# A change to a kernel

A Trainium2 kernel in raw Bass. Each change is traced through the code before it is run; then its result is given, and at the end why.

## The inputs

From the reference program:

~~~python
kernel_name = 'mk_vit_tower_d1_tok_img256_a38d9d'
~~~

The reference program's inputs, by name, type and shape:

~~~text
x: float32 [2, 1, 4096, 256]
L0_tok_d_gamma_batched: float32 [4096, 4096]
L0_tok_Wq: float32 [256, 256]
L0_tok_bq: float32 [256]
L0_tok_Wk: float32 [256, 256]
L0_tok_bk: float32 [256]
L0_tok_Wv: float32 [256, 256]
L0_tok_bv: float32 [256]
L0_tok_Wo: float32 [256, 256]
L0_tok_bo: float32 [256]
L0_tok_prelu_a: float32 []
L0_attn_gamma: float32 [256]
L0_attn_beta: float32 [256]
L0_attn_Wq: float32 [256, 256]
L0_attn_Wk: float32 [256, 256]
L0_attn_Wv: float32 [256, 256]
L0_attn_Wg: float32 [256, 256]
L0_attn_bg: float32 [256]
L0_attn_Wo: float32 [256, 256]
L0_attn_bo: float32 [256]
L0_ffn_attention_mask: float32 [8, 1, 1, 4096]
L0_ffn_wr: float32 [256, 1]
L0_ffn_br: float32 [1]
L0_ffn_w1: float32 [256, 1024]
L0_ffn_b1: float32 [1024]
L0_ffn_w2: float32 [1024, 256]
L0_ffn_b2: float32 [256]
~~~

## The kernel

This version passes the check below. Parts that the changes do not touch are left out, as marked.

~~~python
from contextlib import ExitStack
import concourse.bass as bass
from concourse import mybir
P = 128
CH = 512
TPC = CH // P
GT = 2
RG = 4
RP = 4
EPS = 1e-5
HEADS = 8
F32 = mybir.dt.float32
# ... lines 13 to 20 left out
class Program:
    def __init__(self, nc, ctx, ins, out, batches, tokens, width, heads, hidden):
        self.nc, self.ctx, self.ins, self.out = nc, ctx, ins, out
        self.B, self.T, self.D, self.H, self.F = batches, tokens, width, heads, hidden
        self.KD = width // P
        self.NC = tokens // CH
        self.ST = tokens // P
        self.NG = self.ST // GT
        self.used = {}
    def stand_alone(self, eng):
        eng.sem_inc(self.sem("went_on"), 1)
    def sem(self, name):
        if name not in self.used:
            self.used[name] = self.ctx.enter_context(self.nc.semaphore(name))
        return self.used[name]
def early(c, n):
    return isinstance(c, int) and c < n
def past(eng, sem, n):
    if not early(n, 1):
        eng.wait_ge(sem, n)
def sb(nc, ctx, name, shape, dt=F32):
# ... lines 42 to 53 stand in the diff
        qk_loaded, vo_loaded, loaded, made, rows, prod, kept, hi_ok, lo_ok = (
            pr.sem("w_" + n) for n in ("qk_loaded", "vo_loaded", "loaded", "consts", "rows", "products", "kept",
                                       "hi", "lo"))
        n_loads = 3 * 2 + 1 + 4
        x_ld, x_hi_ok, x_lo_ok = pr.sem("xp_ld0"), pr.sem("xp_hi"), pr.sem("xp_lo")
        x32 = query_tiles(work, KD)[0]
        block = pr.block
        @block.sync
        def _(sp):
# ... lines 63 to 65 left out
            sp.dma_start(x32, ins["xT"][0, 0]).then_inc(x_ld, 16)
            with nc.allow_non_contiguous_dma(reason="bias columns, once"):
# ... lines 68 to 70 left out
                sp.dma_start(W["bo_col"][:, :], ins["tok_bo"].rearrange("(k p) -> p k", p=P)).then_inc(loaded, 16)
            sp.dma_start(W["gamma"][:, :], ins["attn_gamma"].partition_broadcast(P)).then_inc(loaded, 16)
            sp.dma_start(W["beta"][:, :], ins["attn_beta"].partition_broadcast(P)).then_inc(loaded, 16)
            sp.dma_start(W["attn_bo"][:, :], ins["attn_bo"].partition_broadcast(P)).then_inc(loaded, 16)
            sp.dma_start(W["prelu"][:, :], ins["tok_prelu_a"].partition_broadcast(P)).then_inc(loaded, 16)
        @block.gpsimd
        def _(pool):
            nc.gpsimd.memset(ident[:, :], 0.0).then_inc(made, 1)
            nc.gpsimd.memset(ones[:, :], 1.0).then_inc(made, 1)
            pool.wait_ge(made, 2)
            nc.gpsimd.affine_select(out=ident[:, :], in_=ident[:, :], compare_op=ALU.not_equal, fill=1.0,
                                    base=0, pattern=[[-1, P]], channel_multiplier=1).then_inc(made, 1)
        @block.vector
        def _(dve):
# ... lines 85 to 87 left out
            dve.wait_ge(hi_ok, 1)
            nc.vector.tensor_tensor(W["a_lo"][:, :, :], a_f[:, :, :], W["a_hi"][:, :, :].bitcast(F32),
                                    ALU.subtract).then_inc(lo_ok, 1)
            dve.wait_ge(x_hi_ok, 1)
            nc.vector.tensor_tensor(W["x_lo"][:, 0], x32, W["x_hi"][:, 0].bitcast(F32), ALU.subtract).then_inc(x_lo_ok, 1)
            dve.wait_ge(loaded, 16 * n_loads)
            dve.wait_ge(made, 3)
            for k in range(KD):
                nc.vector.tensor_scalar(bq_rows[:, k, :], ones[:, :], bq2[:, k, 0:1], None,
                                        ALU.mult).then_inc(rows, 1)
                nc.vector.tensor_scalar(bv_rows[:, k, :], ones[:, :], bv2[:, k, 0:1], None,
                                        ALU.mult).then_inc(rows, 1)
            dve.wait_ge(prod, KD + 1)
            nc.vector.tensor_copy(W["bk_col"][:, :], pb[:, 0:2 * KD:2]).then_inc(kept, 1)
            for j in range(KD):
                nc.vector.tensor_copy(vo_f[:, j, :], pv[j][:, 0:D + 2]).then_inc(kept, 1)
            nc.vector.tensor_copy(W["v_bias"][:, :], pr_[:, 0:D + 2]).then_inc(kept, 1)
            dve.wait_ge(hi_ok, 2)
            nc.vector.tensor_tensor(W["vo_lo"][:, :, :], vo_f[:, :, :], W["vo_hi"][:, :, :].bitcast(F32),
# ... lines 107 to 114 stand in the diff
            nc.scalar.activation(W["x_hi"][:, 0], x32, ACT.Copy).then_inc(x_hi_ok, 1)
            act.wait_ge(kept, 2 * KD + 1)
            nc.scalar.activation(W["vo_hi"][:, :, :], vo_f[:, :, :], ACT.Copy).then_inc(hi_ok, 1)
        @block.tensor
        def _(pe):
# ... lines 120 to 142 left out
            for k in range(KD):
                last = pe.matmul(pr_[:, D:D + 2], bq_rows[:, k, :], bk2[:, k, :], start=False,
                                 stop=k == KD - 1, skip_group_check=True)
            last.then_inc(prod, 1)
def gram_view(work, D):
# ... lines 148 to 159 stand in the diff
        d_col = sb(nc, ctx, "d_col", [P, ST])
        gate = sb(nc, ctx, "gate", [P, RG, GT, CH])
        p32 = work[:, 0:RP * CH].rearrange("p (i t) -> p i t", i=RP)
        h_sb = work[:, RP * CH:RP * CH + TPC * D].rearrange("p (j d) -> p j d", j=TPC)
        x32 = query_tiles(work, KD)
# ... lines 165 to 177 stand in the diff
        S, Y, TR = pr.banks[0:2], pr.banks[2:4], pr.banks[4:8]
# ... lines 179 to 192 stand in the diff
        w_lo = pr.sem("w_lo")
        block = pr.block
        END = pr.B * NC
# ... lines 196 to 218 left out
        def _(sp):
            def load_x(b, c, sem, h=0):
                sp.dma_start(x32[h], ins["xT"][b, c]).then_inc(sem, 16)
# ... lines 222 to 259 left out
            def load_mn(c, h, last):
                if early(c, 1):
                    sp.wait_ge(mul_done, END * ST - 2 * GT)
                elif early(c, 2):
                    sp.wait_ge(mul_done, END * ST)
                if last:
                    for _, *what in stores[0:2]:
                        store(END - 1, pr.B - 1, NC - 1, *what)
                    sp.wait_ge(st_mn, 16 * END)
                past(sp, g_lo_ok, c - 1)
                for s in range(2):
                    sp.dma_start(gate[:, 2 * h + s, :, :], scratch["mn"][s, c].rearrange("p j d -> p (j d)")).then_inc(
                        gate_ld[2 * h + s], 16)
            sp.wait_ge(st_mn, 16 * (END - 1))
            gram_chunks(sp, lambda c, h: load_mn(c, h, is_last(c)))
        @block.scalar
        def _(act):
            def split_x(half, tile, sem_ld, loads, sem_hi):
# ... lines 278 to 291 stand in the diff
                for m in range(KD):
                    nc.scalar.activation(mnT_sb[:, m, :], TR[2 + m][:, :], ACT.Copy).then_inc(mnT_ok, 1)
            for b in range(pr.B):
                def project(c, J, h):
                    if is_last(c):
                        split_x(0, 0, xm_ld, b * NC + 1, xm_hi)
                    else:
                        act.wait_ge(xp_ld[1 - h], (J + 1 - (1 - h)) * 8 + 16)
                        nc.scalar.activation(x_hi[:, 1 - h], x32[1 - h], ACT.Copy).then_inc(xp_hi, 1)
                    for m in range(KD):
                        past(act, k_lo_ok, J * 2 + m - 3)
                        act.wait_ge(kp, J * 2 + m + 1)
                        nc.scalar.activation(p32[:, 2 * h + m, :], KP[m][:, :], ACT.Identity,
                                             bias=W["bk_col"][:, m:m + 1]).then_inc(k_evac, 1)
                    for m in range(KD):
                        act.wait_ge(k_evac, J * 2 + m + 1)
                        nc.scalar.activation(kt_hi[:, m, bass.ds(c * CH, CH)], p32[:, 2 * h + m, :],
                                             ACT.Copy).then_inc(k_hi_ok, 1)
                    for j in range(TPC):
                        act.wait_ge(v_evac, J * TPC + j + 1)
                        nc.scalar.activation(v_hi[:, c * TPC + j, :], vf[:, j, 0:D], ACT.Copy).then_inc(v_hi_ok, 1)
                chunks(act, b, project)
                def attend(c, M, h):
                    for i in range(ST):
                        if i == 1 and not early(c, 1):
                            keep_y(M - 1)
                        act.wait_ge(mul_done, M * ST + i + 1)
                        past(act, ret_done, M * ST + i - 1)
# ... lines 320 to 330 stand in the diff
                            keep_y(M)
                chunks(act, b, attend)
            def gram(c, h):
                act.wait_ge(gate_ld[2 * h], END * (NG // RG) * 16 + (c - h) * 8 + 16)
                act.wait_ge(gate_ld[2 * h + 1], END * (NG // RG) * 16 + (c - h) * 8 + 16)
                past(act, g_done, c - 1)
# ... lines 337 to 344 stand in the diff
        @block.vector
        def _(dve):
            def split_x(half, sem_hi, sem_lo, J, tile=0):
# ... lines 348 to 364 stand in the diff
                        dve.wait_ge(neg_ok, Q * 2 + i + 1)
                        nc.vector.scalar_tensor_tensor(h_sb[:, 2 * i:2 * i + 2, :], TR[i][:, :], 0.0,
                                                       mn_sb[:, 2 * i:2 * i + 2, :], ALU.max, ALU.add).then_inc(h_ok, 1)
            def moments(Q, part):
                for j in (2 * part, 2 * part + 1):
                    dve.wait_ge(h_ok, Q * 2 + part + 1)
                    nc.vector.bn_stats(stats[:, j, :], h_sb[:, j, :]).then_inc(stats_ok, 1)
                for j in (2 * part, 2 * part + 1):
                    dve.wait_ge(stats_ok, Q * TPC + j + 1)
                    pr.stand_alone(dve)
                    nc.vector.bn_aggr(mv[:, j, :], stats[:, j, :]).then_inc(mv_ok, 1)
            def norm(Q, part):
                dve.wait_ge(rstd_ok, Q + 1)
# ... lines 378 to 386 stand in the diff
                        dve.wait_ge(k_hi_ok, J * 2 + m + 1)
                        nc.vector.tensor_tensor(kt_lo[:, m, bass.ds(c * CH, CH)], p32[:, 2 * h + m, :],
                                                kt_hi[:, m, bass.ds(c * CH, CH)].bitcast(F32),
                                                ALU.subtract).then_inc(k_lo_ok, 1)
                    if is_last(c):
                        split_x(1 - h, xm_hi, xm_lo, b * NC)
                    else:
                        split_x(1 - h, xp_hi, xp_lo, J + 1, 1 - h)
                    for j in range(TPC):
                        past(dve, v_lo_ok, J * TPC + j - 3)
                        dve.wait_ge(vp, J * TPC + j + 1)
                        nc.vector.tensor_tensor(vf[:, j, :], VP[j][:, 0:D + 2], W["v_bias"][:, :],
                                                ALU.add).then_inc(v_evac, 1)
# ... lines 400 to 405 left out
                def attend(c, M, h):
                    def low(i):
                        dve.wait_ge(hi_done, M * ST + i + 1)
                        nc.vector.tensor_tensor(p_lo[:, i % 2, :], p32[:, i % RP, :], p_hi[:, i % 2, :].bitcast(F32),
                                                ALU.subtract).then_inc(lo_done, 1)
                    for i in range(ST):
# ... lines 412 to 414 left out
                        dve.wait_ge(scores, M * ST + i + 1)
                        if j == 0:
                            dve.wait_ge(gate_ld[g % RG], (M * (NG // RG) + g // RG + 1) * 16)
                        past(dve, lo_done, M * ST + i - RP + 1)
                        nc.vector.scalar_tensor_tensor(p32[:, i % RP, :], S[i % 2][:, :], d_col[:, i:i + 1],
# ... lines 420 to 426 stand in the diff
                            split_x(1 - h, xm_hi, xm_lo, M + 1)
                        if not early(M, 1):
# ... lines 429 to 455 stand in the diff
            nc.gpsimd.memset(power[:, :], -0.5).then_inc(power_ok, 1)
            def scale(Q):
                pool.wait_ge(mv_ok, (Q + 1) * TPC)
                pr.stand_alone(pool)
                nc.gpsimd.tensor_scalar(spread[:, :], mv[:, :, 1], 1.0 + EPS, EPS * EPS, ALU.mult,
                                        ALU.add).then_inc(spread_ok, 1)
                pool.wait_ge(spread_ok, Q + 1)
                pool.wait_ge(power_ok, 1)
                nc.gpsimd.tensor_tensor(rstd[:, :], spread[:, :], power[:, :], ALU.pow).then_inc(rstd_ok, 1)
                pool.wait_ge(z_ok, (Q + 1) * TPC)
                for j in range(TPC):
                    nc.gpsimd.tensor_tensor(mn_sb[:, j, :], mn_sb[:, j, :], W["gamma"][:, :],
                                            ALU.mult).then_inc(scaled, 1)
                for j in range(TPC):
                    pool.wait_ge(scaled, Q * TPC + j + 1)
                    nc.gpsimd.tensor_tensor(mn_sb[:, j, :], mn_sb[:, j, :], W["beta"][:, :], ALU.add).then_inc(mn_ok, 1)
                for j in range(TPC):
                    nc.gpsimd.tensor_tensor(h_sb[:, j, :], h_sb[:, j, :], W["attn_bo"][:, :], ALU.add).then_inc(hb_ok, 1)
            for b in range(pr.B):
                def project(c, J, h):
                    for j in range(TPC):
# ... lines 477 to 480 left out
                        nc.gpsimd.tensor_tensor(v_lo[:, c * TPC + j, :], vf[:, j, 0:D],
                                                v_hi[:, c * TPC + j, :].bitcast(F32), ALU.subtract).then_inc(v_lo_ok, 1)
                chunks(pool, b, project)
                def attend(c, M, h):
                    if not early(M, 1):
                        scale(M - 1)
                chunks(pool, b, attend)
# ... lines 488 to 513 stand in the diff
                    for m in range(KD):
                        past(pe, k_evac, J * 2 + m - 1)
                        cols = slice(m * P, (m + 1) * P)
                        n = 0
                        for k in range(KD):
                            for w, x in split_products(W["a_hi"][:, k, cols], W["a_lo"][:, k, cols],
                                                       x_hi[:, h, k, :], x_lo[:, h, k, :]):
# ... lines 521 to 600 left out
def start_mix(pr, W2, heads_in, M, scratch, last_mnT):
    nc, ins, D, KD, END = pr.nc, pr.ins, pr.D, pr.KD, pr.B * pr.NC
    (ld, made, whi, wlo, m_ld, hi_ok, lo_ok, vv, gg) = (pr.sem(n) for n in (
        "hw_ld", "hw_made", "hw_hi", "hw_lo", "mx_m_ld", "mx_hi_ok", "mx_lo_ok", "mx_vv", "mx_gg"))
# ... lines 605 to 608 left out
        sp.wait_ge(pr.sem("ret_done"), END * pr.ST)
# ... lines 610 to 619 left out
        sp.wait_ge(pr.sem("mnT_ok"), END * 2)
# ... lines 621 to 625 left out
        pool.wait_ge(pr.sem("ret_done"), END * pr.ST)
# ... lines 627 to 652 left out
        pe.wait_ge(pr.sem("h_ok"), END * 2)
        pe.wait_ge(pr.sem("mnT_ok"), END * 2)
        values_and_gates(pr, pe, W2, M, 0, 0)
def values_and_gates(pr, pe, W2, M, h, j, gates_free=()):
    cols = slice(j * P, (j + 1) * P)
    vv, gg = pr.sem("mx_vv"), pr.sem("mx_gg")
    for w, bank, sem, b in (("v", M["V"][1], vv, 1), ("v", M["V"][0], vv, 0), ("g", M["GB"][0], gg, 0),
                            ("g", M["GB"][1], gg, 1)):
# ... lines 661 to 669 left out
def head_weights(pr, W2, heads_in, grams, banks):
    nc, D, KD, B = pr.nc, pr.D, pr.KD, pr.B
# ... lines 672 to 677 left out
    ld, made, kept, tp, prod_ok, col_ok, cols_sb, att_ok, step, exp_ok = (pr.sem(n) for n in (
# ... lines 679 to 733 left out
def mix(pr, W2, M, OP, ahead, late, scratch, base, router, mlp_raw, W3):
    nc, ins, D, KD, NC = pr.nc, pr.ins, pr.D, pr.KD, pr.NC
    with ExitStack() as ctx:
# ... lines 737 to 739 left out
        x_first = ahead.x_first = h_in[:, 0, 0]
# ... lines 741 to 801 left out
        def _(act):
            def split(c, h):
                act.wait_ge(m_ld, (c + 1) * 32)
                nc.scalar.activation(m_hi[:, h], m32[:, :, :, :], ACT.Copy).then_inc(hi_ok, 1)
            def norm(c, h, s):
                past(act, st_x[s][h], (c - h) * 8 + 1)
                act.wait_ge(sh_ok, c * 2 + s + 1)
                for j in range(TPC):
                    nc.scalar.activation(xn[:, h, s, j, :], base[:, s, c * TPC + j, :], ACT.Identity,
                                         bias=shift[:, s, j:j + 1], scale=rstd[:, s, j:j + 1]).then_inc(xn_ok[s], 1)
            def blend(c, j):
# ... lines 813 to 819 left out
                for s in range(2):
                    act.wait_ge(gg, n + s + 1)
                    nc.scalar.activation(g_sb[:, s, :], GB[s][:, :], ACT.Sigmoid,
                                         bias=W2["bg_col"][:, j:j + 1]).then_inc(g_ok, 1)
            def high(c, h, j):
                past(act, op, (c - 1) * 4)
                for s in range(2):
                    act.wait_ge(og_ok, c * 4 + 2 * j + s + 1)
                    nc.scalar.activation(og_hi[:, h, s, j, :], og32[:, s, :], ACT.Copy).then_inc(ogh_ok, 1)
            def step(c, h):
                if within(c):
                    blend(c, 0)
                if within(c, -1):
                    split(c + 1, 1 - h)
# ... lines 834 to 840 stand in the diff
                    norm(NC - 2, 0, 1)
                    act.wait_ge(ogl_ok, 4 * NC)
                    ahead.act_split_turned()
# ... lines 844 to 859 left out
        def _(dve):
            def mixed(c, j):
                for s in range(2):
# ... lines 863 to 865 left out
                    nc.vector.scalar_tensor_tensor(o32[:, s, :], V[0][:, :], W2["att"][:, s, 0, j:j + 1], t1[:, s, :],
                                                   ALU.mult, ALU.add).then_inc(o_ok, 1)
# ... lines 868 to 872 left out
            def moments(c, h, s):
                dve.wait_ge(h_ld[h], (c - h) * 16 + 32)
                past(dve, xn_ok[s], c * TPC)
                for i in range(2):
                    dve.wait_ge(op, c * 4 + 2 * s + i + 1)
                    nc.vector.tensor_tensor(base[:, s, bass.ds(c * TPC + 2 * i, 2), :], OP[s][i][:, :],
                                            h_in[:, h, s, 2 * i:2 * i + 2, :], ALU.add).then_inc(h2_ok, 1)
# ... lines 880 to 883 left out
                for j in range(TPC):
                    dve.wait_ge(st_ok, c * 8 + 4 * s + j + 1)
                    pr.stand_alone(dve)
                    nc.vector.bn_aggr(mv[:, s, j, :], stats[:, s, j, :]).then_inc(mv_ok, 1)
# ... lines 888 to 898 left out
            def step(c, h):
# ... lines 900 to 902 left out
                    low(c - 1, 1 - h, 1)
                if within(c):
                    mixed(c, 0)
# ... lines 906 to 912 stand in the diff
                if within(c, 1):
                    moments(c - 1, 1 - h, 0)
                if within(c):
                    low(c, h, 0)
                if isinstance(c, int) and c == NC:
                    ahead.dve_split_turned()
# ... lines 919 to 930 left out
        def _(pool):
# ... lines 932 to 934 left out
            made = pr.sem("mw_made")
            nc.gpsimd.memset(power[:, :, :], -0.5).then_inc(power_ok, 1)
            nc.gpsimd.memset(W3["ones"][:, :], 1.0).then_inc(made, 1)
            pool.wait_ge(made, 1)
            nc.gpsimd.affine_select(out=W3["before"][:, :], in_=W3["ones"][:, :], compare_op=ALU.is_gt, fill=0.0,
                                    base=0, pattern=[[1, P]], channel_multiplier=-1).then_inc(made, 1)
            nc.gpsimd.iota(W3["index"][:, :], pattern=[[1, PIV]], base=1, channel_multiplier=0).then_inc(made, 1)
# ... lines 942 to 982 left out
        def _(pe):
# ... lines 984 to 997 left out
            def step(c, h):
                if within(c) and not early(c, 1):
                    pe.wait_ge(lo_ok, c + 1)
                    past(pe, o_ok, c * 4)
# ... lines 1002 to 1005 left out
                    pe.wait_ge(o_ok, c * 4 + 2)
                    values_and_gates(pr, pe, W2, M, h, 1, (c * 4 + 1, c * 4 + 2))
                if within(c, 1):
# ... lines 1009 to 1044 stand in the diff
        act.wait_ge(self.turned, u + 1)
        for k in range(self.pr.KD):
            act.activation(self.x_hi[h][:, k, :], self.TR[k][:, :], ACT.Copy).then_inc(self.hi_ok, 1)
    def dve_split_turned(self, u=0, h=0):
        dve = self.pr.nc.vector
        for k in range(self.pr.KD):
            dve.wait_ge(self.hi_ok, u * self.pr.KD + k + 1)
            dve.tensor_tensor(self.x_lo[h][:, k, :], self.TR[k][:, :], self.x_hi[h][:, k, :].bitcast(F32),
                              ALU.subtract).then_inc(self.lo_ok, 1)
def mlp(pr, W2, W3, ahead, act_halves, scratch, base, router, work):
    nc, ins, D, KD, NC, ST, F, B = pr.nc, pr.ins, pr.D, pr.KD, pr.NC, pr.ST, pr.F, pr.B
# ... lines 1056 to 1062 stand in the diff
        out_sb = work[:, 0:2 * TPC * D].rearrange("p (h j d) -> p h j d", h=2, j=TPC)
        act32 = work[:, 2 * TPC * D:2 * TPC * D + 2 * CH].rearrange("p (i t) -> p i t", i=2)
        x32 = work[:, 3 * TPC * D:4 * TPC * D].rearrange("p (j d) -> p j d", j=TPC)
        a_hi, a_lo = act_halves
        y = sb(nc, ctx, "y", [P, B * ST, D])
        ahead.x_hi.append(sb(nc, ctx, "fx_hi1", [P, KD, CH], F32R))
        ahead.x_lo.append(sb(nc, ctx, "fx_lo1", [P, KD, CH], F32R))
# ... lines 1070 to 1073 left out
        equal_b, earlier_b = (sb(nc, ctx, n, [P, B, ST], BF16) for n in ("equal_b", "earlier_b"))
        pivots, counts = sb(nc, ctx, "pivots", [P, B, PIV]), sb(nc, ctx, "counts", [P, B * PIV], BF16)
        passed = sb(nc, ctx, "passed", [P, B, PIV, ST], BF16)
        found, digit, need = sb(nc, ctx, "found", [P, B]), sb(nc, ctx, "dig", [P, B]), sb(nc, ctx, "need", [P, B])
# ... lines 1078 to 1086 stand in the diff
        block = pr.block
        x_all = scratch["xn"].rearrange("b c p j d -> (b c) p j d")
        out_all = pr.out.rearrange("b (c j p) d -> (b c) p j d", p=P, j=TPC)
# ... lines 1090 to 1100 left out
        def last(u):
            return isinstance(u, int) and u == NU - 1
# ... lines 1103 to 1109 left out
        def _(sp):
            def load(u):
                sp.dma_start(x32, x_all[u]).then_inc(x_ld, 16)
            def store(k, h):
                sp.wait_ge(out_ok, (k + 1) * TPC)
                sp.dma_start(out_all[k], out_sb[:, h]).then_inc(st_out[h], 16)
            def store_last():
                for j in (0, 2):
                    sp.wait_ge(out_ok, (NU - 1) * TPC + j + 2)
# ... lines 1119 to 1129 stand in the diff
                    for sem in st_x:
                        sp.wait_ge(sem, 8 * NC + 1)
                    sp.wait_ge(pr.sem("mx_w_kept"), NC + 1)
# ... lines 1133 to 1142 left out
        def _(pool):
            def step(u, h):
                pool.wait_ge(x_ld, (u + 1) * 16)
                x = ahead.x_first if early(u, 1) else x32
                nc.gpsimd.tensor_tensor(all_base[:, bass.ds(u * TPC, TPC), :], all_base[:, bass.ds(u * TPC, TPC), :],
                                        x, ALU.add).then_inc(base_ok, 1)
            chunks(pool, step)
        @block.scalar
        def _(act):
            def step(u, h):
                for j in range(FT):
                    act.wait_ge(h1, u * FT + j + 1)
                    past(act, al_ok, u * FT + j - 1)
                    nc.scalar.activation(act32[:, j % 2, :], HB[j % 2][:, :], ACT.Gelu_apprx_tanh,
                                         bias=W3["b1"][:, j:j + 1]).then_inc(gelu_ok, 1)
                    past(act, y_done, u * FT + j - 1)
                    act.wait_ge(gelu_ok, u * FT + j + 1)
# ... lines 1160 to 1167 stand in the diff
                            for sem in st_x:
                                act.wait_ge(sem, 8 * NC + 1)
                        ahead.act_split_turned(u + 1, 1 - h)
            chunks(act, step)
        @block.vector
        def _(dve):
            links = [0]
            def link(ins):
                links[0] += 1
                ins.then_inc(chain, 1)
                dve.wait_ge(chain, links[0])
# ... lines 1179 to 1233 left out
            def keep_y(u):
                dve.wait_ge(y_done, (u + 1) * FT)
                for i in range(2):
                    nc.vector.tensor_tensor(y[:, bass.ds(u * TPC + 2 * i, 2), :], YB[i][:, :], W3["b2"][:, :, :],
                                            ALU.add).then_inc(y_kept, 1)
            def give(k, h):
                past(dve, st_out[h], (k - h) * 8)
                dve.wait_ge(base_ok, k + 1)
                for j in range(TPC):
                    dve.wait_ge(y_kept, k * 2 + j // 2 + 1)
                    nc.vector.scalar_tensor_tensor(out_sb[:, h, j, :], y[:, k * TPC + j, :],
                                                   all_pick[:, bass.ds(k * TPC + j, 1)], all_base[:, k * TPC + j, :],
                                                   ALU.mult, ALU.add).then_inc(out_ok, 1)
            def step(u, h):
                for j in range(FT):
                    dve.wait_ge(ah_ok, u * FT + j + 1)
                    nc.vector.tensor_tensor(a_lo[:, j % 2, :], act32[:, j % 2, :], a_hi[:, j % 2, :].bitcast(F32),
                                            ALU.subtract).then_inc(al_ok, 1)
                    if j == 0 and not early(u, 1):
                        if early(u, 2):
                            dve.wait_ge(b2_ld, 32)
                        keep_y(u - 1)
                    if early(u, 1) and 1 <= j <= 4:
                        ahead.route_last(j - 1)
                    if early(u, 1) and j == 6:
                        dve.wait_ge(pr.sem("mx_w_kept"), NC + 1)
# ... lines 1260 to 1267 stand in the diff
                        for k, kh in given(u, h)[j // 5:j // 5 + 1]:
                            give(k, kh)
                    if early(u, SEARCH) and not early(u, 1):
# ... lines 1271 to 1286 left out
        def _(pe):
            def second(u, j):
                pe.wait_ge(al_ok, u * FT + j + 1)
# ... lines 1290 to 1301 left out
                mm.then_inc(y_done, 1)
            def step(u, h):
                pe.wait_ge(lo_ok, (u + 1) * KD)
                for j in range(FT):
# ... lines 1306 to 1308 left out
                    for k in range(KD):
                        for w, x in split_products(W3["w1_hi"][:, k, cols], W3["w1_lo"][:, k, cols],
                                                   ahead.x_hi[h][:, k, :], ahead.x_lo[h][:, k, :]):
                            n += 1
                            mm = pe.matmul(HB[j % 2][:, :], w, x, start=n == 1, stop=n == 3 * KD)
                    mm.then_inc(h1, 1)
                    if j >= LAG:
                        second(u, j - LAG)
                    elif j == 0 and not early(u, 1):
# ... lines 1318 to 1324 stand in the diff
                        pe.matmul(CB[:, 0:B * PIV], W3["ones"][:, :], counts[:, :], start=True, stop=True).then_inc(summed, 1)
                    if isinstance(u, int) and u == SEARCH and j == 1:
                        pe.wait_ge(counted, 2 * STEPS + 1)
                        flat = (equal_b[:, :, :].rearrange("p b t -> p (b t)"), earlier_b[:, :, :].rearrange("p b t -> p (b t)"))
                        pe.matmul(TIES[:, 0:B * ST], W3["before"][:, :], flat[0], start=True, stop=False, skip_group_check=True)
                        pe.matmul(TIES[:, 0:B * ST], W3["ones"][:, :], flat[1], start=False, stop=True, skip_group_check=True)
                        pe.matmul(TIES[:, 256:256 + B], W3["ones"][:, :], above_n[:, :], start=False, stop=True,
                                  skip_group_check=True).then_inc(summed, 1)
# ... lines 1333 to 1336 left out
def tokenizer_tables(pr, ctx):
    nc, KD, D = pr.nc, pr.KD, pr.D
    W = {n: sb(nc, ctx, n, [P, D]) for n in ("gamma", "beta", "attn_bo")}
    W["prelu"] = sb(nc, ctx, "prelu", [P, 1])
    W["bo_col"], W["bk_col"] = sb(nc, ctx, "bo_col", [P, KD]), sb(nc, ctx, "bk_col", [P, KD])
    W["kt"] = sb(nc, ctx, "kt", [P, 2, KD, pr.T], F32R)
    W["x_hi"], W["x_lo"] = (sb(nc, ctx, n, [P, 2, KD, CH], F32R) for n in ("x_hi", "x_lo"))
    W["v_bias"] = sb(nc, ctx, "v_bias", [P, D + 2])
    W["a_hi"], W["a_lo"] = (sb(nc, ctx, n, [P, KD, D], F32R) for n in ("a_hi", "a_lo"))
    W["vo_hi"], W["vo_lo"] = (sb(nc, ctx, n, [P, KD, D + 2], F32R) for n in ("vo_hi", "vo_lo"))
    return W
def build(nc, ins, out, batches, tokens, width, heads, hidden):
    KD, NC, FT = width // P, tokens // CH, hidden // P
    with ExitStack() as ctx:
        pr = Program(nc, ctx, ins, out, batches, tokens, width, heads, hidden)
        scratch = {n: nc.dram_tensor(f"scratch_{n}", (batches, NC, P) + s, F32, kind="Internal").ap() for n, s in (
# ... lines 1353 to 1374 stand in the diff
            W3[x] = halves[:, i * n:(i + 1) * n].rearrange("p (k n) -> p k n", k=KD if i < 2 else FT)
        M = {"m32": piece[:, :].rearrange("p (b k t) -> p b k t", b=2, k=KD),
# ... lines 1377 to 1387 stand in the diff
            W2["bg_col"], W2["att"] = sb(nc, phase, "bg_col", [P, KD]), sb(nc, phase, "att_w", [P, 2, 2, KD])
            for x in "vgo":
                W2[x + "_hi"], W2[x + "_lo"] = (sb(nc, phase, f"w{x}{n}", [P, KD, width], F32R) for n in ("_hi", "_lo"))
            with ExitStack() as heads_phase:
                heads_in = {n: sb(nc, heads_phase, f"hw_{n}", shape) for n, shape in (
                    [(x, [P, KD, width]) for x in "vgokq"] +
                    [("prod", [P, 4, KD, width]), ("same_head", [P, P]), ("ones", [P, 2]), ("cols", [P, 16]),
# ... lines 1395 to 1400 left out
def _layouts(inputs):
# ... lines 1402 to 1404 left out
    B, _, T, D = x.shape
# ... lines 1406 to 1420 left out
def kernel(**inputs):
    import concourse.bacc as bacc
    from concourse.bass_utils import run_bass_kernel_spmd
    arrays, (B, T, D, F) = _layouts(inputs)
    nc = bacc.Bacc("TRN2", target_bir_lowering=False, num_devices=1, dynamic_dma_scratch_size=1024)
    ins = {n: nc.dram_tensor(f"in_{n}", a.shape, mybir.dt.from_np(a.dtype), kind="ExternalInput").ap()
# ... lines 1427 to 1431 left out
~~~

## The check

Each version is built for the chip and then run in the instruction-level simulator with its race detector on. The run must end, and the outputs must be finite and agree with the reference within bounds. A version can fail by a data race, a semaphore race, a deadlock, NaN or inf, wrong values, a read of memory that it has not written, or a refusal by the build. The simulator fills memory that was never written with NaN and refuses most reads of bytes that still belong to an earlier tile.

## Change 1, to the kernel above

~~~diff
--- before.py
+++ after.py
@@ -42,12 +42,12 @@
     return ctx.enter_context(nc.sbuf_tensor(name, shape, dt))
 def ps(nc, ctx, name, shape=(P, CH), dt=F32):
     return ctx.enter_context(nc.psum_tensor(name, list(shape), dt))
-def setup_weights(pr, W, ident_r, work):
+def setup_weights(pr, W, ident, work):
     nc, ins, KD, D = pr.nc, pr.ins, pr.KD, pr.D
     with ExitStack() as ctx:
         wqT, wkT, wvT, wo = (sb(nc, ctx, n, [P, KD, D]) for n in ("wqT", "wkT", "wvT", "wo"))
         bq2, bk2, bv2 = (sb(nc, ctx, n, [P, KD, 2]) for n in ("bq2", "bk2", "bv2"))
-        ones, ident = sb(nc, ctx, "ones_setup", [P, P]), sb(nc, ctx, "ident", [P, P])
+        ones = sb(nc, ctx, "ones_setup", [P, P])
         bq_rows, bv_rows = (sb(nc, ctx, n, [P, KD, P]) for n in ("bq_rows", "bv_rows"))
         a_f, vo_f = sb(nc, ctx, "a_f", [P, KD, D]), sb(nc, ctx, "vo_f", [P, KD, D + 2])
         pa, pv, (pb, pr_) = pr.banks[0:2], pr.banks[2:4], pr.banks[4:6]
@@ -107,8 +107,6 @@
                                     ALU.subtract).then_inc(lo_ok, 1)
         @block.scalar
         def _(act):
-            act.wait_ge(made, 3)
-            nc.scalar.activation(ident_r[:, :], ident[:, :], ACT.Copy).then_inc(made, 1)
             act.wait_ge(kept, KD)
             nc.scalar.activation(W["a_hi"][:, :, :], a_f[:, :, :], ACT.Copy).then_inc(hi_ok, 1)
             act.wait_ge(x_ld, 16)
@@ -148,12 +146,12 @@
     return work[:, 0:4 * 2 * D].rearrange("p (i n) -> p i n", i=4)
 def query_tiles(work, KD):
     return [work[:, (RP + i * KD) * CH:(RP + (i + 1) * KD) * CH].rearrange("p (k t) -> p k t", k=KD) for i in (1, 0)]
-def tokenizer(pr, W, ident_r, scratch, work):
+def tokenizer(pr, W, ident, scratch, work):
     nc, ins, D, KD, NC, ST, NG = pr.nc, pr.ins, pr.D, pr.KD, pr.NC, pr.ST, pr.NG
     assert KD == 2 and NG % RG == 0 and NC % 2 == 0 and pr.B == 2 and RG * GT * CH == 2 * 2 * TPC * D
     PAIRS = NC // 2
     TURN_Y, RECTIFY, MOMENTS, NORM, SPLIT_X = 4, 5, 7, 10, 12
-    MN_HI, MN_LO, TURN_MN, KEEP_MN = (max(n, ST * m // 16) for n, m in ((13, 7), (14, 8), (15, 10), (15, 12)))
+    TURN_MN, KEEP_MN = (max(n, ST * m // 16) for n, m in ((15, 10), (15, 12)))
     with ExitStack() as ctx:
         kt_hi, kt_lo = W["kt"][:, 0], W["kt"][:, 1]
         v_hi, v_lo = (sb(nc, ctx, n, [P, ST, D], F32R) for n in ("v_hi", "v_lo"))
@@ -165,13 +163,11 @@
         x_hi, x_lo = W["x_hi"], W["x_lo"]
         p_hi, p_lo = (sb(nc, ctx, n, [P, 2, CH], F32R) for n in ("p_hi", "p_lo"))
         vf = sb(nc, ctx, "vf", [P, TPC, D + 2])
-        turn_hi, turn_lo = (sb(nc, ctx, n, [P, TPC * D], F32R) for n in ("turn_hi", "turn_lo"))
+        yT = sb(nc, ctx, "yT", [P, KD, CH])
         mn_sb = sb(nc, ctx, "mn_sb", [P, TPC, D])
         mnT_sb = sb(nc, ctx, "mnT_sb", [P, KD, CH])
         stats, mv = sb(nc, ctx, "stats", [P, TPC, 6]), sb(nc, ctx, "mv", [P, TPC, 2])
         spread, rstd, power = (sb(nc, ctx, n, [P, TPC]) for n in ("spread", "rstd", "power"))
-        yT_hi, yT_lo = (t[:, :].rearrange("p (m t) -> p m t", m=KD) for t in (turn_hi, turn_lo))
-        mn_hi, mn_lo = (t[:, :].rearrange("p (j d) -> p j d", j=TPC) for t in (turn_hi, turn_lo))
         g32 = gate[:, :, :, :].rearrange("p (h b) g t -> p h b (g t)", h=2)
         g_hi, g_lo = (W["kt"][:, :, :, :].rearrange("p i k t -> p (i k t)")[:, i * 4 * TPC * D:(i + 1) * 4 * TPC * D]
                       .rearrange("p (h b n) -> p h b n", h=2, b=2) for i in range(2))
@@ -179,14 +175,14 @@
         KP, VP, G = S, [Y[0], Y[1], TR[0], TR[1]], [S[0], S[1], Y[0], Y[1]]
         pr.last_mnT = mnT_sb[:, :, :]
         (xp_hi, xp_lo, kp, k_evac, k_hi_ok, k_lo_ok, vp, v_evac, v_hi_ok, v_lo_ok, d_ok,
-         xm_ld, xm_hi, xm_lo, scores, mul_done, hi_done, lo_done, ret_done, y_hi_ok, y_evac,
+         xm_ld, xm_hi, xm_lo, scores, mul_done, hi_done, lo_done, ret_done, y_evac,
          y_turned, neg_ok, h_ok, stats_ok, mv_ok, spread_ok, rstd_ok, z_ok, scaled, mn_ok, hb_ok,
-         mn_hi_ok, mn_lo_ok, mn_turned, mnT_ok, st_h, st_mn, st_mnT, power_ok, g_hi_ok, g_lo_ok,
+         mn_turned, mnT_ok, st_h, st_mn, st_mnT, power_ok, g_hi_ok, g_lo_ok,
          g_done) = (pr.sem(n) for n in (
             "xp_hi", "xp_lo", "kp", "k_evac", "k_hi_ok", "k_lo_ok", "vp", "v_evac", "v_hi_ok",
             "v_lo_ok", "d_ok", "xm_ld", "xm_hi", "xm_lo", "scores", "mul_done", "hi_done", "lo_done",
-            "ret_done", "y_hi_ok", "y_evac", "y_turned", "neg_ok", "h_ok", "stats_ok", "mv_ok", "spread_ok",
-            "rstd_ok", "z_ok", "scaled", "mn_ok", "hb_ok", "mn_hi_ok", "mn_lo_ok", "mn_turned", "mnT_ok",
+            "ret_done", "y_evac", "y_turned", "neg_ok", "h_ok", "stats_ok", "mv_ok", "spread_ok",
+            "rstd_ok", "z_ok", "scaled", "mn_ok", "hb_ok", "mn_turned", "mnT_ok",
             "st_h", "st_mn", "st_mnT", "power_ok", "g_hi_ok", "g_lo_ok", "g_done"))
         gate_ld = [pr.sem(f"gate_ld{r}") for r in range(RG)]
         xp_ld = [pr.sem(f"xp_ld{h}") for h in range(2)]
@@ -278,14 +274,11 @@
                 act.wait_ge(sem_ld, loads * 16)
                 nc.scalar.activation(x_hi[:, half], x32[tile], ACT.Copy).then_inc(sem_hi, 1)
             def keep_y(Q):
+                past(act, y_turned, Q)
                 act.wait_ge(ret_done, (Q + 1) * ST)
                 for m in range(KD):
-                    nc.scalar.activation(yT_hi[:, m, :], Y[m][:, :], ACT.Identity,
-                                         bias=W["bo_col"][:, m:m + 1]).then_inc(y_hi_ok, 1)
-            def split_mn(Q):
-                act.wait_ge(mn_ok, (Q + 1) * TPC)
-                act.wait_ge(y_turned, Q + 1)
-                nc.scalar.activation(mn_hi, mn_sb[:, :, :], ACT.Copy).then_inc(mn_hi_ok, 1)
+                    nc.scalar.activation(yT[:, m, :], Y[m][:, :], ACT.Identity,
+                                         bias=W["bo_col"][:, m:m + 1]).then_inc(y_evac, 1)
             def keep_mnT(Q):
                 past(act, st_mnT, Q * 16)
                 act.wait_ge(mn_turned, Q + 1)
@@ -320,11 +313,8 @@
                         nc.scalar.activation(p_hi[:, i % 2, :], p32[:, i % RP, :], ACT.Copy).then_inc(hi_done, 1)
                         if i == SPLIT_X and not is_last(c):
                             split_x(1 - h, 0, xm_ld, M + 2, xm_hi)
-                        if not early(M, 1):
-                            if i == MN_HI:
-                                split_mn(M - 1)
-                            if i == KEEP_MN:
-                                keep_mnT(M - 1)
+                        if i == KEEP_MN and not early(M, 1):
+                            keep_mnT(M - 1)
                     if is_last(c):
                         if b < pr.B - 1:
                             split_x(0, 0, xp_ld[0], (b + 1) * PAIRS + 1, xp_hi)
@@ -337,8 +327,6 @@
                 nc.scalar.activation(g_hi[:, h], g32[:, h], ACT.Copy).then_inc(g_hi_ok, 1)
                 if early(c, 1):
                     keep_y(END - 1)
-                if isinstance(c, int) and c == NC - 2:
-                    split_mn(END - 1)
                 if is_last(c):
                     keep_mnT(END - 1)
             gram_chunks(act, gram)
@@ -348,17 +336,13 @@
                 dve.wait_ge(sem_hi, J + 1)
                 nc.vector.tensor_tensor(x_lo[:, half], x32[tile], x_hi[:, half].bitcast(F32),
                                         ALU.subtract).then_inc(sem_lo, 1)
-            def keep_y(Q):
-                for m in range(KD):
-                    dve.wait_ge(y_hi_ok, Q * 2 + m + 1)
-                    nc.vector.scalar_tensor_tensor(yT_lo[:, m, :], Y[m][:, :], W["bo_col"][:, m:m + 1],
-                                                   yT_hi[:, m, :].bitcast(F32), ALU.add, ALU.subtract).then_inc(y_evac, 1)
             def rectify(Q, part):
                 for i in range(2):
                     if part == 0:
                         dve.wait_ge(y_turned, Q + 1)
                         past(dve, st_h, Q * 16)
                         past(dve, st_mn, Q * 16)
+                        past(dve, mn_turned, Q)
                         nc.vector.tensor_scalar(mn_sb[:, 2 * i:2 * i + 2, :], TR[i][:, :], 0.0, W["prelu"][:, 0:1],
                                                 ALU.min, ALU.mult).then_inc(neg_ok, 1)
                     else:
@@ -378,9 +362,6 @@
                 for j in (2 * part, 2 * part + 1):
                     nc.vector.tensor_scalar(mn_sb[:, j, :], h_sb[:, j, :], mv[:, j, 0:1], rstd[:, j:j + 1],
                                             ALU.subtract, ALU.mult).then_inc(z_ok, 1)
-            def split_mn(Q):
-                dve.wait_ge(mn_hi_ok, Q + 1)
-                nc.vector.tensor_tensor(mn_lo, mn_sb[:, :, :], mn_hi.bitcast(F32), ALU.subtract).then_inc(mn_lo_ok, 1)
             for b in range(pr.B):
                 def project(c, J, h):
                     def low_k(m):
@@ -420,7 +401,6 @@
                                                        gate[:, g % RG, j, :], ALU.add, ALU.mult).then_inc(mul_done, 1)
                         if i == 0 and not early(c, 1):
                             low(0)
-                            keep_y(M - 1)
                         elif i > 1 or i == 1 and early(c, 1):
                             low(i - 1)
                         if i == SPLIT_X + 1 and not is_last(c):
@@ -429,27 +409,21 @@
                             for at, what in ((RECTIFY, rectify), (MOMENTS, moments), (NORM, norm)):
                                 if i in (at, at + 1):
                                     what(M - 1, i - at)
-                            if i == MN_LO:
-                                split_mn(M - 1)
                     low(ST - 1)
                     if is_last(c):
                         if b < pr.B - 1:
                             split_x(0, xp_hi, xp_lo, (b + 1) * NC)
-                            keep_y(M)
                 chunks(dve, b, attend)
             def gram(c, h):
                 dve.wait_ge(g_hi_ok, c + 1)
                 nc.vector.tensor_tensor(g_lo[:, h], g32[:, h], g_hi[:, h].bitcast(F32), ALU.subtract).then_inc(g_lo_ok, 1)
                 if early(c, 1):
-                    keep_y(END - 1)
                     for what in (rectify, moments):
                         for part in range(2):
                             what(END - 1, part)
                 elif early(c, 2):
                     for part in range(2):
                         norm(END - 1, part)
-                if isinstance(c, int) and c == NC - 2:
-                    split_mn(END - 1)
             gram_chunks(dve, gram)
         @block.gpsimd
         def _(pool):
@@ -488,26 +462,24 @@
             scale(END - 1)
         @block.tensor
         def _(pe):
-            def turn(out, hi, lo):
-                pe.matmul(out, hi, ident_r[:, :], start=True, stop=False)
-                return pe.matmul(out, lo, ident_r[:, :], start=False, stop=True)
             def turn_y(Q):
                 pe.wait_ge(y_evac, (Q + 1) * 2)
                 for j in range(TPC):
                     for m in range(KD):
                         t = slice(j * P, (j + 1) * P)
-                        last = turn(TR[j // 2][:, (j % 2) * D + m * P:(j % 2) * D + (m + 1) * P],
-                                    yT_hi[:, m, t], yT_lo[:, m, t])
+                        last = pe.transpose(TR[j // 2][:, (j % 2) * D + m * P:(j % 2) * D + (m + 1) * P],
+                                            yT[:, m, t], ident[:, :])
                 last.then_inc(y_turned, 1)
             def turn_mn(Q):
                 past(pe, mnT_ok, Q * 2)
-                pe.wait_ge(mn_lo_ok, Q + 1)
+                pe.wait_ge(mn_ok, (Q + 1) * TPC)
                 for m in range(KD):
                     for j in range(TPC):
                         d = slice(m * P, (m + 1) * P)
-                        last = turn(TR[2 + m][:, j * P:(j + 1) * P], mn_hi[:, j, d], mn_lo[:, j, d])
+                        last = pe.transpose(TR[2 + m][:, j * P:(j + 1) * P], mn_sb[:, j, d], ident[:, :])
                 last.then_inc(mn_turned, 1)
             pe.wait_ge(w_lo, 1)
+            pe.wait_ge(pr.sem("w_consts"), 3)
             for b in range(pr.B):
                 def project(c, J, h):
                     pe.wait_ge(xp_lo, J + 1)
@@ -834,7 +806,6 @@
                 if within(c):
                     high(c, h, 0)
                 if isinstance(c, int) and c == NC:
-                    ahead.act_split(x_first)
                     act.wait_ge(raw_ld, 48)
                     for x in ("w1", "w2"):
                         nc.scalar.activation(W3[x + "_hi"], mlp_raw[x], ACT.Copy).then_inc(pr.sem("mw_hi"), 1)
@@ -906,7 +877,6 @@
                 if within(c, 2) and within(c):
                     route(c - 2, h, 0)
                 if isinstance(c, int) and c == NC:
-                    ahead.dve_split(x_first)
                     dve.wait_ge(pr.sem("mw_hi"), 1)
                     nc.vector.tensor_tensor(W3["w1_lo"], mlp_raw["w1"], W3["w1_hi"].bitcast(F32),
                                             ALU.subtract).then_inc(pr.sem("mw_lo1"), 1)
@@ -1009,36 +979,23 @@
                     project(c - 1, 1 - h, 1)
             chunks(pe, step)
             pe.wait_ge(g_ok, 4 * NC)
-            ahead.pe_turn()
+            ahead.pe_turn(x_first)
 STEPS = 4
 PIV = 15
 SEARCH = 5
 class AheadOfMLP:
-    def __init__(self, pr, ident_r, s_hi, s_lo, x_hi, x_lo, TR):
-        self.pr, self.ident_r, self.s_hi, self.s_lo, self.TR = pr, ident_r, s_hi, s_lo, TR
+    def __init__(self, pr, ident, x_hi, x_lo, TR):
+        self.pr, self.ident, self.TR = pr, ident, TR
         self.x_hi, self.x_lo = [x_hi], [x_lo]
-        (self.x_ld, self.shi_ok, self.slo_ok, self.turned, self.hi_ok, self.lo_ok) = (pr.sem("ff_" + n) for n in (
-            "x_ld", "shi_ok", "slo_ok", "turned", "hi_ok", "lo_ok"))
-    def act_split(self, x32, u=0):
-        pr, act = self.pr, self.pr.nc.scalar
-        past(act, self.turned, u)
-        if early(u, 1):
-            act.wait_ge(pr.sem("mx_lo_ok"), pr.NC)
-        act.wait_ge(self.x_ld, (u + 1) * 16)
-        act.activation(self.s_hi, x32, ACT.Copy).then_inc(self.shi_ok, 1)
-    def dve_split(self, x32, u=0):
-        dve = self.pr.nc.vector
-        dve.wait_ge(self.shi_ok, u + 1)
-        dve.tensor_tensor(self.s_lo, x32, self.s_hi.bitcast(F32), ALU.subtract).then_inc(self.slo_ok, 1)
-    def pe_turn(self, u=0):
+        self.x_ld, self.turned, self.hi_ok, self.lo_ok = (pr.sem("ff_" + n) for n in (
+            "x_ld", "turned", "hi_ok", "lo_ok"))
+    def pe_turn(self, x32, u=0):
         pe, KD = self.pr.nc.tensor, self.pr.KD
         past(pe, self.lo_ok, u * KD)
-        pe.wait_ge(self.slo_ok, u + 1)
+        pe.wait_ge(self.x_ld, (u + 1) * 16)
         for k in range(KD):
             for j in range(TPC):
-                out, d = self.TR[k][:, j * P:(j + 1) * P], slice(k * P, (k + 1) * P)
-                pe.matmul(out, self.s_hi[:, j, d], self.ident_r[:, :], start=True, stop=False)
-                t = pe.matmul(out, self.s_lo[:, j, d], self.ident_r[:, :], start=False, stop=True)
+                t = pe.transpose(self.TR[k][:, j * P:(j + 1) * P], x32[:, j, k * P:(k + 1) * P], self.ident[:, :])
         t.then_inc(self.turned, 1)
     def act_split_turned(self, u=0, h=0):
         act = self.pr.nc.scalar
@@ -1056,7 +1013,7 @@
     FT, NU = F // P, B * NC
     K = max(1, int(0.5 * pr.T)) - 1
     LAG = 2
-    SPLIT, TURN, SPLIT_T = 1, 3, 4
+    TURN, SPLIT_T = 3, 4
     CATCH_UP = SEARCH - 2
     assert FT == 8 and SEARCH == STEPS + 1 and NU >= SEARCH + CATCH_UP + 2
     with ExitStack() as ctx:
@@ -1078,9 +1035,9 @@
         reach, zero = sb(nc, ctx, "reach", [P, B, PIV]), sb(nc, ctx, "zero", [P, ST])
         above_n = sb(nc, ctx, "above_n", [P, B], BF16)
         YB, CB, TIES, HB = pr.banks[0:2], pr.banks[2], pr.banks[3], pr.banks[4:6]
-        (x_ld, slo_ok, lo_ok, base_ok, h1, gelu_ok, ah_ok, al_ok, y_done, y_kept, chain, counted, summed, out_ok,
+        (x_ld, turned, lo_ok, base_ok, h1, gelu_ok, ah_ok, al_ok, y_done, y_kept, chain, counted, summed, out_ok,
          b2_ld) = (
-            pr.sem("ff_" + n) for n in ("x_ld", "slo_ok", "lo_ok", "base_ok", "h1", "gelu_ok", "ah_ok", "al_ok",
+            pr.sem("ff_" + n) for n in ("x_ld", "turned", "lo_ok", "base_ok", "h1", "gelu_ok", "ah_ok", "al_ok",
                                         "y_done", "y_kept", "chain", "counted", "summed", "out_ok", "b2_ld"))
         st_x = [pr.sem(f"mx_st_x{s}{h}") for s in range(2) for h in range(2)]
         st_out = [pr.sem(f"ff_st_out{h}") for h in range(2)]
@@ -1119,11 +1076,12 @@
                     sp.dma_start(out_all[NU - 1, :, j:j + 2], out_sb[:, 1, j:j + 2]).then_inc(st_out[1], 16)
             def step(u, h):
                 if not last(u) and not early(u, 1):
-                    sp.wait_ge(slo_ok, u + 1)
+                    sp.wait_ge(turned, u + 1)
                     sp.wait_ge(base_ok, u + 1)
                     load(u + 1)
                 if early(u, 1):
                     sp.wait_ge(pr.sem("mw_lo1"), 1)
+                    sp.wait_ge(x_ld, 16)
                     load(1)
                     for s in range(2):
                         ahead.store_last(s)
@@ -1160,8 +1118,6 @@
                     nc.scalar.activation(a_hi[:, j % 2, :], act32[:, j % 2, :], ACT.Copy).then_inc(ah_ok, 1)
                     if early(u, 1) and j < 2:
                         ahead.norm_last(j)
-                    if j == SPLIT and not last(u):
-                        ahead.act_split(x32, u + 1)
                     if j == SPLIT_T and not last(u):
                         if early(u, 1):
                             act.wait_ge(pr.sem("mx_w_kept"), NC + 1)
@@ -1260,8 +1216,6 @@
                         for sem in st_x:
                             dve.wait_ge(sem, 8 * NC + 1)
                         make_keys()
-                    if j == SPLIT and not last(u):
-                        ahead.dve_split(x32, u + 1)
                     if j == SPLIT_T and not last(u):
                         ahead.dve_split_turned(u + 1, 1 - h)
                     if j in (3, 6):
@@ -1318,7 +1272,7 @@
                         for back in range(LAG, 0, -1):
                             second(u - 1, FT - back)
                     if j == TURN and not last(u):
-                        ahead.pe_turn(u + 1)
+                        ahead.pe_turn(x32, u + 1)
                     if early(u, SEARCH) and not early(u, 1) and j % 4 == 3:
                         n = 2 * (u - 1) + j // 4
                         pe.wait_ge(counted, n + 1)
@@ -1353,22 +1307,21 @@
             ("h", (TPC, width)), ("mn", (TPC, width)), ("mnT", (KD, CH)), ("xn", (TPC, width)))}
         pr.block = ctx.enter_context(nc.Block())
         banks = pr.banks = [ps(nc, ctx, f"bank{i}") for i in range(8)]
-        ident_r = sb(nc, ctx, "ident_r", [P, P], F32R)
+        ident = sb(nc, ctx, "ident", [P, P])
         work = sb(nc, ctx, "work", [P, 2 * KD * hidden])
         with ExitStack() as phase:
             W = tokenizer_tables(pr, phase)
-            setup_weights(pr, W, ident_r, work)
-            tokenizer(pr, W, ident_r, scratch, work)
+            setup_weights(pr, W, ident, work)
+            tokenizer(pr, W, ident, scratch, work)
         base = sb(nc, ctx, "base", [P, batches, pr.ST, width])
         router = sb(nc, ctx, "router", [P, batches, pr.ST])
         W2 = {"wr": sb(nc, ctx, "wr", [P, width]), "br": sb(nc, ctx, "br", [P, 1])}
         W3 = {"b1": sb(nc, ctx, "b1", [P, FT]), "digit": sb(nc, ctx, "digit", [P, PIV])}
         W3["ones"], W3["before"] = sb(nc, ctx, "ones", [P, P], BF16), sb(nc, ctx, "before", [P, P], BF16)
         W3["index"] = sb(nc, ctx, "index", [P, PIV], I32)
-        places = [-(-nc.sbuf_base // 32) * 32]
         piece = sb(nc, ctx, "piece", [P, 2 * TPC * width])
         halves = sb(nc, ctx, "halves", [P, 4 * KD * hidden], F32R)
-        places.append(-(-nc.sbuf_base // 32) * 32)
+        late_at = -(-nc.sbuf_base // 32) * 32
         late = sb(nc, ctx, "late", [P, 8 * CH])
         n = KD * hidden
         for i, x in enumerate(("w1_hi", "w1_lo", "w2_hi", "w2_lo")):
@@ -1377,11 +1330,9 @@
              "V": banks[4:6], "GB": banks[6:8]}
         M["m_hi"], M["m_lo"] = (halves[:, i * 2 * n:(i + 1) * 2 * n].rearrange(
             "p (h b k t) -> p h b k t", h=2, b=2, k=KD) for i in range(2))
-        s_hi, s_lo = (nc.alloc_sbuf_tensor_at(n, [P, TPC, width], F32R, offset=places[0] + i * TPC * width * 4)[:, :, :]
-                      for i, n in enumerate(("xn_hi", "xn_lo")))
-        x_hi, x_lo, a_hi, a_lo = (nc.alloc_sbuf_tensor_at(n, [P, 2, CH], F32R, offset=places[1] + i * 2 * CH * 4)
+        x_hi, x_lo, a_hi, a_lo = (nc.alloc_sbuf_tensor_at(n, [P, 2, CH], F32R, offset=late_at + i * 2 * CH * 4)
                                   for i, n in enumerate(("fx_hi0", "fx_lo0", "act_hi", "act_lo")))
-        ahead = AheadOfMLP(pr, ident_r, s_hi, s_lo, x_hi, x_lo, banks[6:8])
+        ahead = AheadOfMLP(pr, ident, x_hi, x_lo, banks[6:8])
         mlp_raw = {"w2": work[:, 0:n].rearrange("p (k n) -> p k n", k=FT),
                    "w1": work[:, n:2 * n].rearrange("p (k n) -> p k n", k=KD)}
         with ExitStack() as phase:
~~~

### Trace

1. Hunks, in order.
- `setup_weights` takes a persistent `ident`, and its local `ident` goes.
- The ACT copy into `ident_r` goes, so `made` ends at 3 instead of 4.
- `turn_hi`/`turn_lo` (4 KiB each) become one fp32 `yT` (4 KiB). Semaphores `y_hi_ok`, `mn_hi_ok` and `mn_lo_ok` go.
- ACT `keep_y` writes `yT` and increments `y_evac`. ACT and DVE `split_mn` and DVE `keep_y` go.
- `rectify` gains `past(dve, mn_turned, Q)`.
- PE `turn_y`/`turn_mn` become fp32 transposes into `TR`. PE gains a wait on `w_consts` 3.
- In mix, `act_split`/`dve_split` go, and `pe_turn(x_first)` waits for `x_ld`.
- In mlp, SP waits for `turned` in place of `slo_ok`, plus `x_ld` 16 before `load(1)`.
- In build, `s_hi`/`s_lo` go and `late_at` replaces `places[1]`.

2. `ident`. Written by Pool: memset, then `affine_select`, with `made` reaching 1+1+1 = 3. The printed DVE wait is `made, 3`, which is still met. PE now has `pe.wait_ge(pr.sem("w_consts"), 3)` before any turn, on the same semaphore name ("w_" + "consts"). A hidden PE line in setup could in principle wait for 4, but only the removed copy made 4, and no printed line asks for it. `ident` is allocated outside the phases, so it outlives mix and mlp. Closed on the printed lines.

3. Is the transpose legal? `pe.transpose(TR..., yT[:, m, t], ident)` has fp32 128×128 input, fp32 PSUM output and fp32 identity. PSUM page of the Trainium skill: transposes write the input dtype uncast, and clearing written-bits does not clear data. Eight transposes pack 128-column blocks into TR[0] and TR[1], none accumulating, so neighbouring blocks survive. In `turn_y`, j=3, m=1 gives TR[1] columns 384:512, inside the bank. `turn_mn` fills TR[2+m] columns j*128, also up to 512. Closed.

4. `yT` reuse. ACT `keep_y(Q)` does `past(act, y_turned, Q)`, then writes m=0,1, with `y_evac` reaching 2(Q+1). Q=0: no wait. Q=1: needs `y_turned` 1, that is `turn_y(0)` finished. PE waits `y_evac (Q+1)*2`, the old count. Can ACT block for ever? `keep_y(M-1)` at i=1 needs `turn_y(M-2)`, which belongs to the previous chunk; rectify at i=5 of that chunk already required it. At the end of batch 0, `keep_y(M)` needs `turn_y(M-1)`, done in chunk M. At END-1 the same holds. No cycle.

5. `y_evac` used to come from DVE, so it also proved that DVE had finished `rectify(Q-1)` before PE overwrote TR[0]/TR[1]. Is that write-after-read now open? ACT `keep_y(Q)` waits `ret_done (Q+1)*ST`. The return matmuls of chunk Q use `p_lo`, so they follow `lo_done` for every i of chunk Q. On DVE, `low(ST-1)` comes after `rectify(Q-1)` at i=5,6. DVE is a strict FIFO, as the VectorE queue is described. The chain DVE → `lo_done` → PE → `ret_done` → ACT → `y_evac` keeps the order. The PE wait on `lo_done` is in left-out lines, but those lines are unchanged. The y results in Y banks 2 and 3 are now read only by ACT, whose increment is the one PE waits for.

6. For the turn, `mn_sb` is now read by PE instead of ACT and DVE. Writers: DVE `rectify` and `norm`, then Pool gamma and beta. PE waits `mn_ok (Q+1)*TPC`, which is Pool's last write of each j. The next writer, `rectify(Q+1)` part 0, waits `mn_turned` ≥ Q+1, that is `turn_mn(Q)`. First trip Q=0 waits for nothing. The middle works: `turn_mn(Q-1)` sits in chunk Q, and `rectify(Q)` in chunk Q+1. Last: gram c=0 `rectify(END-1)` wants `mn_turned` = END-1, reached in attend chunk END-1. `mlp` asserts NU ≥ 5+3+2 = 10 with B = 2, so NC ≥ 6 as an even number; gram 0 and the last turn are far apart. PE waiting on `mn_ok` at TURN_MN needs Pool, which needs DVE `norm` at i=10,11, before i=15 at the least. No cycle.
`mnT` side: `past(pe, mnT_ok, Q*2)` still guards TR[2], TR[3].

7. Gram tail: `turn_mn(END-1)` waits for Pool `scale(END-1)`, fed by DVE `norm` in gram 1. The old place needed split_mn at NC-2 ≥ 4, later than gram 1, so the new dependency is a subset of the old one. Closed.

8. Addresses. The tokenizer phase loses 4 KiB after `vf`. `mn_sb`, `mnT_sb` and the small tables slide down, nothing before `vf` moves, and total use falls. Could a phase-2 buffer written early now fall on live `mnT_sb`? With T near 4096 (an inference from the shapes), piece, halves, late, weights and the printed `heads_in` sum to about 156 KiB decimal from the phase start, against `gate` at about 160,000 bytes and `yT` at about 188,700. Early loads stay below both. Mix buffers may cover the upper area, but they covered the old locations' neighbourhood too, and their hidden waits cannot be checked.

9. Mix end, ACT. Removed with `act_split`: `wait mx_lo_ok NC`. The next ACT writes are `W3["w1_hi"]` = halves[0:n] and `w2_hi` = halves[2n:3n], on `m_hi`/`m_lo` h=0. Are their readers ordered? Chunk NC-1 uses h=1; h=0 last held chunk NC-2. ACT `blend(NC-1, 0)` waited `gg`, which PE incremented after `lo_ok` NC and after all its reads of `m_hi`/`m_lo` for NC-2. So both Pool and PE are behind. DVE's `w1_lo` on halves[n:2n] waits `mw_hi` 1, incremented at the same place in ACT's stream where `shi_ok` was. Same cover as before.

10. `pe_turn(x_first)`: `x_ld` ≥ 16, and `pe.wait_ge(g_ok, 4 * NC)` frees GB = TR banks 6 and 7 from ACT sigmoid reads. `act_split_turned(0)` writes `fx_hi0` in `late`; `act.wait_ge(ogl_ok, 4 * NC)` covers DVE's last `low(NC-1)` before it. Closed.

11. `x_first` lives in mix memory and PE reads it; who overwrites it in mlp? ACT waited `turned` 1 in `act_split_turned(0)`; DVE waited `hi_ok`, behind it. SP: `mw_lo1` no longer implies that the read is done, but `load(1)` targets `work`, and the later loads come after `ahead.store_last`, whose data come from ACT's `norm_last` in mlp, after `turned`. Closed as far as printed.

12. `x_ld` as one semaphore for several DMAs. The DMA page warns that two in flight can fill each other's count. `load(1)` now has `sp.wait_ge(x_ld, 16)`, so load 0 has fully landed. `load(2)` at u=1 waits `turned` 2 and `base_ok` 2, both behind `x_ld` 32. `pe_turn(x32, 1)` at u=0, j=3 needs 32, supplied by `load(1)`. `pe_turn(x32, 2)` needs 48, supplied after `turned` 2. Last: the turn of NU-1 at u=NU-2, load at u=NU-2 waits `turned` NU-1, reached in step NU-3. No cycle, no early overwrite.

13. Weighing. Values are unchanged: an exact transpose replaces a hi+lo pair. Waits on deleted semaphores are deleted together with their increments. The riskiest new access is PE reading `mn_sb` directly, closed by `past(dve, mn_turned, Q)`; next is TR[0]/TR[1] overwrite, closed through `ret_done`. What remains is hidden overlap of shifted buffers, a race if anything. The forecast is a pass.

Verdict before the run: it passes the check (chance of passing: 83 in 100).

### Result

The version passed the check. It also gave the right result on a Trainium2 chip.

## Why change 1 passed

A near version failed with a semaphore race:

~~~text
SemaphoreRace: PE (I-17103) waits for semaphore $156 ff_x_ld >= 16, which can be met by SP (I-14881) (incremented it to 16) and also by SP (I-17114) (incremented it to 32): on hardware the wait may pass after either.
~~~

From that version to this one:

~~~diff
--- before.py
+++ after.py
@@ -1082,4 +1082,5 @@
                 if early(u, 1):
                     sp.wait_ge(pr.sem("mw_lo1"), 1)
+                    sp.wait_ge(x_ld, 16)
                     load(1)
                     for s in range(2):
~~~

The place most easily broken is the handover of `ff_x_ld` from load 0 to `load(1)`. Before the change, `ahead.dve_split(x_first)` stood ahead of DVE's `mw_lo1` increment. It waited `shi_ok`, which ACT raised only after `act.wait_ge(self.x_ld, (u + 1) * 16)`. So `sp.wait_ge(pr.sem("mw_lo1"), 1)` proved that load 0 had landed.

The change removes both splits. `mw_lo1` then follows only `raw_ld` 48 and `mw_hi`, as far as printed, while `pe_turn(x_first)` now makes PE wait on `x_ld` for 16. The new `sp.wait_ge(x_ld, 16)` before `load(1)` restores the order.

The near version differs by that line alone, and its message names the two increments: SP to 16 and SP to 32, both able to meet PE's wait for 16. The rule that a wait must not be reachable by an increment it did not count, ordered neither after the wait nor after the increments it counted, fits the message. The Trainium skill's DMA page gives the mechanism: two DMAs in flight on one semaphore can fill each other's count. A stale read of `x_first` by PE in the near version on a chip is likely possible but not run.

Later loads need no such line: `turned` `u + 1` follows PE's wait for `x_ld` at `(u + 1) * 16`.

The trace in hindsight. The forecast was right. Step 12 decided it: it cited the shared-semaphore warning and closed it with `sp.wait_ge(x_ld, 16)`, though it did not say that `mw_lo1` used to carry this order.

Step 8 is false: "piece, halves, late, weights and the printed `heads_in` sum to about 156 KiB". The large printed ones come to 8,192 + 32,768 + 16,384 + 12,288 + 18,432 = 88,064 bytes; only with `base` (65,536 at the assumed 4096 tokens) do they approach 156,000 bytes, about 152 KiB.

Step 8 guessed at T and at hidden waits; steps 2, 5, 9 and 11 leaned partly on left-out lines. The pass settles those doubts for the simulator, and the chip run gave the right result.

To carry over. When a change deletes a compute step that waited on a DMA semaphore, check whether a later wait relied on that step to prove the first load landed before the next load raises the same semaphore.
